# A change to a kernel

A Trainium2 kernel in Tile for eight cores. Each change is traced through the code before it is run; then its result is given, and at the end why.

## The inputs

From the reference program:

~~~python
kernel_name = 'mk_recurrent_d1_jaxref_r2_12dc44'
~~~

The reference program's inputs, by name, type and shape, before any split over the cores:

~~~text
L0_attn_x: bfloat16 [4, 1024, 1024]
L0_attn_qkv_w: bfloat16 [3072, 1024]
L0_attn_qkv_norm_w: bfloat16 [1024]
L0_attn_proj_w: bfloat16 [1024, 1024]
L0_attn_proj_norm_w: bfloat16 [1024]
L0_attn_norm_w: bfloat16 [1024]
L0_attn_s: bfloat16 [16]
L0_ffn_weight: bfloat16 [1024, 1024]
L0_ffn_bias: bfloat16 [1024]
~~~

## The kernel

This version passes the check below.

~~~python
import concourse.bass as bass
from concourse import mybir
from concourse.libnrt import (
    PhysicalAddress,
    get_dma_mask_from_physical,
    logical_to_physical_core_id,
)
from concourse.kernels.custom_comms.operand import DstId, remote_transfer
from concourse.masks import make_identity
F32 = mybir.dt.float32
BF = mybir.dt.bfloat16
U16 = mybir.dt.uint16
ALU = mybir.AluOpType
AF = mybir.ActivationFunctionType
AX = mybir.AxisListType
ET = mybir.EngineType
EPS32 = 1.1920928955078125e-07
NSTEP = 8
def input_shard_spec():
    hg = ("core_b", "hbm")
    return {
        "L0_attn_x": ("core_a", None, None),
        "L0_attn_proj_w": (hg, None),
        "L0_attn_norm_w": (hg,),
        "L0_attn_proj_norm_w": (hg,),
        "L0_attn_s": (hg,),
        "L0_ffn_weight": (hg, None),
        "L0_ffn_bias": (hg,),
    }
def _peers(arm):
    first = arm.logical - arm.logical % 8
    phys = [
        logical_to_physical_core_id(first + r, arm.node_id_4, trn_type="TRN2")
        for r in range(8)
    ]
    return arm.logical % 8, phys
def _split(me, dsts, total):
    per, taken, out = total // len(dsts), 0, {}
    for d in sorted(dsts, key=lambda d: bin(get_dma_mask_from_physical(me, d)).count("1")):
        free = get_dma_mask_from_physical(me, d) & ~taken
        mine = [e for e in range(16) if free >> e & 1][:per]
        assert len(mine) == per
        out[d] = sum(1 << e for e in mine)
        taken |= out[d]
    return [out[d] for d in dsts]
def kernel(tc, ins, outs):
    with tc.manual_schedule():
        _body(tc, ins, outs)
def _body(tc, ins, outs):
    nc = tc.nc
    x = ins["L0_attn_x"]
    qkv_w = ins["L0_attn_qkv_w"]
    proj_w = ins["L0_attn_proj_w"]
    ffn_w = ins["L0_ffn_weight"]
    out = outs[0]
    V, S, G, T = nc.vector, nc.scalar, nc.gpsimd, nc.tensor
    pools = []
    def pool(**kw):
        p = tc.tile_pool(**kw)
        pools.append(p)
        return p.__enter__()
    const = pool(name="const", bufs=1)
    wpool = pool(name="wpool", bufs=1)
    xin = pool(name="xin", bufs=1)
    hpool = pool(name="hpool", bufs=2)
    small = pool(name="small", bufs=4)
    zpool = pool(name="zpool", bufs=3)
    wkeep = pool(name="wkeep", bufs=1)
    wtmp_cm = tc.tile_pool(name="wtmp", bufs=1)
    wtmp = wtmp_cm.__enter__()
    psM = pool(name="psM", bufs=4, space=bass.MemoryType.PSUM)
    psS = pool(name="psS", bufs=2, space=bass.MemoryType.PSUM)
    psO = pool(name="psO", bufs=1, space=bass.MemoryType.PSUM)
    def sb(shape, dt=F32, name=None):
        return const.tile(shape, dt, name=name)
    wh = [[wtmp.tile([128, 1024], BF, name="wh%d_%d" % (j, i)) for i in range(2)] for j in range(3)]
    wn = {j: wkeep.tile([128, 2, 1024], BF, name="wn%d" % j) for j in (3, 4)}
    ffn_v = ffn_w[:, :].rearrange("(a p) d -> p a d", p=128)
    nc.scalar.dma_start(out=wn[3][:, 0, :], in_=ffn_v[:, 0, :])
    s_row = sb([1, 4], BF, "s_row")
    nc.scalar.dma_start(out=s_row[:], in_=ins["L0_attn_s"][:].unsqueeze(0))
    vec = sb([12, 128], BF, "vec")
    bias_bc = sb([128, 256], BF, "bias_bc")
    pid = nc.sync.partition_id()
    hg, bg = pid % 4, pid // 4
    xt = {}
    def load_x(rnd, bb):
        t = xin.tile([128, 1024], BF, name="xt%d" % bb)
        nc.sync.dma_start(out=t[:], in_=x[bb, bass.ds(hg * 128 + rnd * 512, 128), :])
        xt[rnd, bb] = t
    row0, row1 = hg * 256 + bg * 128, hg * 256 - bg * 128 + 128
    def load_qkv(j, i):
        row = row1 + j * 1024 if i else row0 + j * 1024
        nc.sync.dma_start(out=wh[j][i][:], in_=qkv_w[bass.ds(row, 128), :])
    load_x(0, 0)
    nc.sync.dma_start(out=wn[3][:, 1, :], in_=ffn_v[:, 1, :])
    load_x(0, 1)
    for j in range(3):
        load_qkv(j, 0)
    nc.sync.dma_start(out=vec[0:8, :], in_=ins["L0_attn_qkv_norm_w"][:].rearrange("(k p) -> k p", p=128))
    nc.sync.dma_start(out=vec[8:10, :], in_=ins["L0_attn_norm_w"][:].rearrange("(k p) -> k p", p=128))
    nc.sync.dma_start(out=vec[10:12, :], in_=ins["L0_attn_proj_norm_w"][:].rearrange("(k p) -> k p", p=128))
    nc.sync.dma_start(out=bias_bc[:], in_=ins["L0_ffn_bias"][:].partition_broadcast(128))
    bg_v = nc.vector.partition_id() // 4
    bg_s = nc.scalar.partition_id() // 4
    ones = sb([128, 128], F32, "ones")
    V.memset(ones[:], 1.0)
    onesb = sb([128, 128], BF, "onesb")
    V.memset(onesb[:], 1.0)
    mhalf = sb([128, 4], F32, "mhalf")
    V.memset(mhalf[:], -0.5)
    ident = sb([128, 128], BF, "ident")
    make_identity(nc, ident[:])
    iota_t = sb([128, 128], F32, "iota_t")
    G.iota(iota_t[:], pattern=[[1, 128]], base=0, channel_multiplier=0, allow_small_or_imprecise_dtypes=True)
    diff = sb([128, 128], F32, "diff")
    G.iota(diff[:], pattern=[[1, 128]], base=0, channel_multiplier=-1, allow_small_or_imprecise_dtypes=True)
    rev = sb([128, 1], F32, "rev")
    G.iota(rev[:], pattern=[[1, 1]], base=128, channel_multiplier=-1, allow_small_or_imprecise_dtypes=True)
    V.tensor_scalar(out=diff[:], in0=diff[:], scalar1=0.0, scalar2=None, op0=ALU.max)
    VP, SB = [], []
    for i in range(2):
        VP.append(sb([128, 2, 4, 64], BF, "VP%d" % i))
        t = sb([128, 2, 2, 128], BF, "SB%d" % i)
        G.memset(t[:], 0.0)
        SB.append(t)
    S32 = [sb([128, 2, 2, 64], F32, "S32_%d" % i) for i in range(2)]
    mall = [sb([128, 8, 2], F32, "mall%d" % i) for i in range(3)]
    hT = [[wpool.tile([128, 1028], BF, name="hT%d_%d" % (c, bb)) for bb in range(2)] for c in range(NSTEP)]
    LAST = NSTEP - 1
    yall = [sb([128, 4, 520], BF, "yall%d" % c) for c in range(LAST)]
    yl = [sb([128, 4, 264], BF, "yl%d" % bb) for bb in range(2)]
    dpool = pool(name="dpool", bufs=1, space=bass.MemoryType.DRAM)
    obuf = [dpool.tile([4, 128, 1024], BF, name="obuf%d" % c) for c in range(LAST - 1)]
    ol = [[sb([128, 8, 256], BF, "ol%d_%d" % (c, bb)) for bb in range(2)] for c in range(2)]
    groups = [list(range(8))]
    nsem = [3, 6, NSTEP + 1, NSTEP + 6, 4]
    col = tc.collective(
        replica_groups=groups, sems=sum(nsem),
        shared_outs=[t[:] for t in mall] + [t[:] for h in hT for t in h] + [t[:] for t in yall + yl + obuf + ol[0] + ol[1]])
    cc = col.__enter__()
    free_sems = list(cc.sems)
    def take(n):
        r = free_sems[:n]
        del free_sems[:n]
        return r
    sem_m = take(3)
    sem_h = take(6)
    sem_y = take(NSTEP + 1)
    sem_o = take(NSTEP + 4)
    sem_o6 = take(1)
    sem_o5 = take(1) + sem_o[LAST - 2:LAST - 1]
    slots = {"y": take(2), "o": take(2)}
    def m_key(i):
        return ("o", i - 6)
    def h_key(i):
        return ("y", i - 10)
    unsettled = {}
    def slot_of(key):
        (kind, i) = key
        ring = slots[kind]
        for k in [k for k in unsettled if k[0] == kind and (k[1] - i) % len(ring) == 0]:
            settle(k)
        return ring[i % len(ring)]
    def sent(key, slot, n, src):
        unsettled[key] = (slot, n, src)
    def settle(key):
        if key in unsettled:
            slot, n, src = unsettled.pop(key)
            cc.wait_inc(slot, n, acquire_for_writing=[src], block_collective=True)
    def mean_send(i, src):
        slot = slot_of(m_key(i))
        for arm in tc.SwitchCoreId([ET.Pool], n=256):
            r, phys = _peers(arm)
            tr = []
            for d, m in zip(phys, _split(phys[r], phys, 16)):
                pa = PhysicalAddress.from_phys(d)
                tr.append(remote_transfer(dst_ids=[DstId(rid=pa.rid, pnc=pa.pnc)], dma_engine_mask=m,
                                          remote_sem=sem_m[i].sem, src=src, dst=mall[i][:, r, :]))
            cc.remote_dma_fused(tr, local_sem=slot)
        sent(m_key(i), slot, 16, src)
        cc.wait_inc(sem_m[i], 16, acquire=[mall[i][:]])
    def group_send(key, src, dst_of, sem):
        slot = slot_of(key)
        for arm in tc.SwitchCoreId([ET.Pool], n=256):
            r, phys = _peers(arm)
            me, g0 = phys[r], r - r % 4
            dsts = phys[g0:g0 + 4]
            tr = []
            for d, m in zip(dsts, _split(me, dsts, 16)):
                pa = PhysicalAddress.from_phys(d)
                tr.append(remote_transfer(dst_ids=[DstId(rid=pa.rid, pnc=pa.pnc)], dma_engine_mask=m,
                                          remote_sem=sem.sem, src=src, dst=dst_of(r % 4)))
            cc.remote_dma_fused(tr, local_sem=slot)
        sent(key, slot, 16, src)
    def ln_stats(rnd, bb):
        st = small.tile([128, 2, 6], F32, name="st")
        for i in range(2):
            V.bn_stats(out=st[:, i, :], in_=xt[rnd, bb][:, i * 512:(i + 1) * 512])
        mv = small.tile([128, 2], F32, name="mv")
        V.bn_aggr(out=mv[:], in_=st[:])
        return (mv, *ln_tail(mv[:, 1:2], 1.0))
    def ln_tail(var, scale, eng=V):
        a = small.tile([128, 2], F32, name="xa")
        eng.tensor_scalar(out=a[:, 0:1], in0=var, scalar1=(1.0 + EPS32) * scale, scalar2=EPS32 * 1e-5, op0=ALU.mult, op1=ALU.add)
        eng.tensor_scalar(out=a[:, 1:2], in0=var, scalar1=scale, scalar2=1e-5, op0=ALU.mult, op1=ALU.add)
        ap = small.tile([128, 2], F32, name="xap")
        G.tensor_tensor(out=ap[:], in0=a[:], in1=mhalf[:, 0:2], op=ALU.pow)
        return a, ap
    def ln_sum_act(rnd, bb, eng):
        xv = xt[rnd, bb]
        mv = small.tile([128, 2], F32, name="mv")
        sums = small.tile([128, 2], F32, name="xsum")
        jv = new_z()[:, 0:4, :].rearrange("p k f -> p (k f)")
        S.activation(out=jv, in_=xv[:], func=AF.Copy, accum_out=sums[:, 0:1])
        eng.tensor_scalar(out=mv[:, 0:1], in0=sums[:, 0:1], scalar1=1.0 / 1024, scalar2=None, op0=ALU.mult)
        eng.tensor_scalar(out=mv[:, 1:2], in0=sums[:, 0:1], scalar1=-1.0 / 1024, scalar2=None, op0=ALU.mult)
        return mv, sums, jv
    def ln_sq_act(rnd, bb, mv, sums, jv):
        S.activation(out=jv, in_=xt[rnd, bb][:], func=AF.Square, bias=mv[:, 1:2], accum_out=sums[:, 1:2])
    def ln_ratio(stats, hs, part):
        mv, a, ap = stats
        if part == 0:
            ic = small.tile([128, 2], F32, name="xic")
            V.tensor_scalar(out=ic[:, 0:1], in0=ap[:, 1:2], scalar1=a[:, 0:1], scalar2=ap[:, 0:1], op0=ALU.mult, op1=ALU.mult)
            V.memset(hs[:, 1026:1028], 0.0)
            st_ic[0] = ic
        else:
            ic = st_ic[0]
            V.tensor_copy(out=hs[:, 1024:1025], in_=ic[:, 0:1])
            V.tensor_tensor(out=hs[:, 1025:1026], in0=ic[:, 0:1], in1=hs[:, 1024:1025], op=ALU.subtract)
    st_ic = {}
    def ln_apply(rnd, bb, stats, late=False):
        mv, a, ap = stats
        h = hpool.tile([128, 1024], BF, name="h")
        V.tensor_scalar(out=h[:], in0=xt[rnd, bb][:], scalar1=mv[:, 0:1], scalar2=ap[:, 0:1],
                        op0=ALU.subtract, op1=ALU.mult)
        hs = hpool.tile([128, 1028], BF, name="hsend")
        if not late:
            ln_ratio(stats, hs, 0)
            ln_ratio(stats, hs, 1)
        return h, hs
    def h_transpose(h):
        ps = psM.tile([128, 8, 128], BF, name="psT", tag="mm")
        for k in range(8):
            T.transpose(ps[:, k, :], h[:, k * 128:(k + 1) * 128], ident[:])
        return ps
    def send_h(i, rnd, bb, hs, lo=0, hi=1028):
        group_send(h_key(i), hs[:, lo:hi], lambda g: hT[g + 4 * rnd][bb][:, lo:hi], sem_h[i])
        cc.wait_inc(sem_h[i], 16, acquire=[hT[g + 4 * rnd][bb][:, lo:hi] for g in range(4)])
    wq = wpool.tile([128, 8, 256], BF, name="wq")
    wkv = wpool.tile([128, 8, 512], BF, name="wkv")
    wf = wpool.tile([128, 8, 256], BF, name="wf")
    wp = wpool.tile([128, 8, 256], BF, name="wp")
    wT = [wq[:], wkv[:, :, 0:256], wkv[:, :, 256:512], wf[:], wp[:]]
    wabs = {}
    def w_and(j):
        t = wkeep.tile([128, 1024], BF, name="wabs", bufs=3)
        src = wh[j][0][:] if j < 3 else wn[j][:, bass.ds(bg_v, 1), :].rearrange("p a d -> p (a d)")
        V.tensor_scalar(out=t[:].bitcast(U16), in0=src.bitcast(U16), scalar1=0x7FFF, scalar2=None, op0=ALU.bitwise_and)
        wabs[j] = t
    def w_sum(j, dst):
        for i in range(8):
            T.matmul(dst, lhsT=wabs[j][:, i * 128:(i + 1) * 128], rhs=onesb[:, 0:1], start=i == 0, stop=i == 7)
    def w_tr(j, a):
        ps = psM.tile([128, 8, 128], BF, name="psT", tag="mm")
        for k in range(8):
            src = wh[j][a] if j < 3 else wn[j][:, a, :]
            T.transpose(ps[:, k, :], src[:, k * 128:(k + 1) * 128], ident[:])
        return ps
    def half(t, i, eng):
        b = bg_s if eng is S else bg_v
        return t[:, :, bass.ds(b * -128 + 128 if i else b * 128, 128)]
    def w_ev(j, a, ps, eng):
        if j < 3:
            dst = half(wT[j], a, eng)
        else:
            dst = wT[j][:, :, a * 128:(a + 1) * 128]
        if eng is S:
            S.copy(out=dst, in_=ps[:])
        else:
            V.tensor_copy(out=dst, in_=ps[:])
    def z_act(z, w, inv):
        S.activation(out=z, in_=w, func=AF.Copy, scale=inv, bias=192.0)
    def z_dve(z, w, inv):
        V.tensor_scalar(out=z, in0=w, scalar1=inv, scalar2=192.0, op0=ALU.mult, op1=ALU.add)
    def z_low(z):
        V.tensor_scalar(out=z, in0=z, scalar1=-192.0, scalar2=-1.0, op0=ALU.add, op1=ALU.max)
    def z_high(w, z):
        V.tensor_scalar(out=w, in0=z, scalar1=1.0, scalar2=None, op0=ALU.min)
    def z_high_nw(w, z, nw):
        for k in range(8):
            V.tensor_scalar(out=w[:, k, :], in0=z[:, k, :], scalar1=1.0, scalar2=nw[:, k:k + 1], op0=ALU.min, op1=ALU.mult)
    def new_z():
        return zpool.tile([128, 8, 256], BF, name="z")
    def mean_in(i):
        tot = sb([128, 2], F32, "tot%d" % i)
        V.tensor_reduce(out=tot[:], in_=mall[i][:].rearrange("p r f -> p f r"), axis=AX.X, op=ALU.add)
        return tot
    st = {}
    def warm(n):
        for i in range(n):
            T.matmul(wps[:], lhsT=onesb[:], rhs=wn[3][:, 0, 0:256], start=True, stop=True)
    def htv(c, bb, k):
        return hT[c][bb][:, k * 128:(k + 1) * 128]
    def new_mm():
        return psM.tile([128, 2, 256], F32, name="mm", tag="mm")
    def qk_mm(c, j, ps, bb):
        for p in range(2):
            for k in range(8):
                T.matmul(ps[:, p, bb * 128:(bb + 1) * 128], lhsT=wT[j][:, k, p * 128:(p + 1) * 128],
                         rhs=htv(c, bb, k), start=k == 0, stop=k == 7)
    def q_ev(c, ps):
        qt = work.tile([128, 2, 256], BF, name="qt")
        S.copy(out=qt[:], in_=ps[:])
        if c == 0:
            ffn_ev(0, psf[0])
            ffn_ev(1, psf[1])
        ql = work.tile([128, 2, 2, 128], BF, name="ql")
        V.tensor_tensor(out=ql[:], in0=ps[:].rearrange("q p (b t) -> q p b t", b=2),
                        in1=lamq[:].unsqueeze(2).to_broadcast([128, 2, 2, 128]), op=ALU.mult)
        st["qt", c], st["ql", c] = qt, ql
    def k_ev(c, ps, bb=None):
        if not bb:
            st["kt", c] = work.tile([128, 2, 256], BF, name="kt")
        sl = slice(0, 256) if bb is None else slice(bb * 128, (bb + 1) * 128)
        S.copy(out=st["kt", c][:, :, sl], in_=ps[:, :, sl])
    def tok_mm(c, j, ps, bb, ks=range(8)):
        for k in ks:
            T.matmul(ps[:, bb, :], lhsT=htv(c, bb, k), rhs=wT[j][:, k, :], start=k == 0, stop=k == 7)
    def v_ev(c, ps, bb=None):
        vv = VP[c % 2][:].rearrange("q b h e -> q b (h e)")
        if bb is None:
            S.copy(out=vv, in_=ps[:])
        else:
            S.copy(out=vv[:, bb, :], in_=ps[:, bb, :])
    def scores(c, bbs=(0, 1)):
        last = c == NSTEP - 1
        qt, kt = st["qt", c], st["kt", c]
        nb = len(bbs)
        sps = [psS.tile([128, nb, 2, 128], F32, name="sc") for h in range(2)]
        for i, bb in enumerate(bbs):
            sl = slice(bb * 128, (bb + 1) * 128)
            for p in range(2):
                for h in range(2):
                    hs = slice(64 * h, 64 * h + 64)
                    T.matmul(sps[h][:, i, p, :], lhsT=kt[hs, p, sl], rhs=qt[hs, p, sl], start=True, stop=True)
        if not last:
            kps = [psM.tile([128, 2, 2, 64], BF, name="kps", tag="mm") for h in range(2)]
            for bb in bbs:
                for p in range(2):
                    for h in range(2):
                        hs = slice(64 * h, 64 * h + 64)
                        T.transpose(kps[h][:, bb, p, :], kt[hs, p, bb * 128:(bb + 1) * 128], ident[hs, hs])
        def masked():
            mv = mask[:].rearrange("q (p h) t -> q h p t", h=2)
            for h in range(2):
                pm = work.tile([128, nb, 2, 128], BF, name="pm%d" % nb, bufs=3)
                V.tensor_tensor(out=pm[:], in0=sps[h][:], in1=mv[:, h].unsqueeze(1).to_broadcast([128, nb, 2, 128]), op=ALU.mult)
                for i, bb in enumerate(bbs):
                    st["pr", bb, h] = pm[:, i]
        def decayed():
            kr = work.tile([128, 2, 4, 64], BF, name="kr")
            lv = lamr[:].rearrange("q (p h) -> q h p", h=2)
            for h in range(2):
                V.tensor_tensor(out=kr[:].rearrange("q b (p h) d -> q h b p d", h=2)[:, h], in0=kps[h][:],
                                in1=lv[:, h].unsqueeze(1).unsqueeze(3).to_broadcast([128, 2, 2, 64]), op=ALU.mult)
            st["kr"] = kr
        if c == 0:
            decayed()
        masked()
        if 0 < c < LAST:
            decayed()
    def ops_mm(c, bbs=(0, 1)):
        vp, sbd = VP[c % 2], SB[(c + 1) % 2]
        ql = st["ql", c]
        if c < LAST:
            ops = st["ops"] = psO.tile([128, 2, 2, 128], F32, name="ops")
            dst = {bb: [ops[:, p, bb, :] for p in range(2)] for bb in bbs}
        else:
            (bb,) = bbs
            st["ops", bb] = [psO.tile([128, 128], F32, name=n) for n in ("ops", "kvps")]
            dst = {bb: [t[:] for t in st["ops", bb]]}
        if c > 0:
            for bb in bbs:
                for p in range(2):
                    T.matmul(dst[bb][p], lhsT=sbd[:, bb, p, :], rhs=ql[:, p, bb, :],
                             start=c == LAST or (bb == 0 and p == 0), stop=False)
        for bb in bbs:
            for p in range(2):
                for h in range(2):
                    T.matmul(dst[bb][p][64 * h:64 * h + 64], lhsT=vp[:, bb, 2 * p + h, :],
                             rhs=st["pr", bb, h][:, p, :], start=c == 0,
                             stop=c in (0, LAST) or (bb == 1 and p == 1))
    def kv_mm(c):
        vp, kr = VP[c % 2], st["kr"]
        kvp = psO.tile([128, 2, 2, 64], F32, name="kvps")
        for bb in range(2):
            for p in range(2):
                for h in range(2):
                    T.matmul(kvp[64 * h:64 * h + 64, bb, p, :], lhsT=kr[:, bb, 2 * p + h, :],
                             rhs=vp[:, bb, 2 * p + h, :], start=True, stop=True)
        st["kvp"] = kvp
    def y_scale(c):
        ops = st["ops"]
        ysend = work.tile([128, 520], BF, name="ysend", bufs=3)
        sq = work.tile([128, 2, 2, 128], BF, name="sq")
        S.activation(out=sq[:], in_=ops[:], func=AF.Square)
        for p in range(2):
            V.tensor_scalar(out=ysend[:, p * 256:(p + 1) * 256], in0=ops[:, p, :, :].rearrange("q b t -> q (b t)"),
                            scalar1=nwy[:, p:p + 1], scalar2=None, op0=ALU.mult)
        st["ysend"], st["sq"] = ysend, sq
    def y_scale_last(bb):
        ysend = work.tile([128, 264], BF, name="ysl", bufs=2)
        sq = work.tile([128, 2, 128], BF, name="sql", bufs=2)
        for i in range(2):
            S.activation(out=sq[:, 1 - i, :], in_=st["ops", bb][1 - i][:], func=AF.Square)
            V.tensor_scalar(out=ysend[:, i * 128:(i + 1) * 128], in0=st["ops", bb][i][:], scalar1=nwy[:, i:i + 1],
                            scalar2=None, op0=ALU.mult)
        return ysend, sq
    def stats_last(bb, ysend, sq):
        sps = psM.tile([128, 2], F32, name="stl", tag="mm")
        for p in (1, 0):
            T.matmul(sps[:], lhsT=sq[:, p, :], rhs=stw[:, p, :], start=p == 1, stop=p == 0)
        V.tensor_scalar(out=ysend[:, 256:258], in0=sps[:], scalar1=cst[:, 0:1], scalar2=None, op0=ALU.add)
        V.scalar_tensor_tensor(out=ysend[:, 258:260], in0=sps[:], scalar=cst[:, 0:1], in1=ysend[:, 256:258],
                               op0=ALU.add, op1=ALU.subtract)
        V.memset(ysend[:, 260:264], 0.0)
        i = LAST + bb
        group_send(("y", i), ysend[:], lambda g: yl[bb][:, g, :], sem_y[i])
        cc.wait_inc(sem_y[i], 16, acquire=[yl[bb][:]])
    def kv_add(c):
        s_new, kvp = S32[c % 2], st["kvp"]
        if c == 0:
            V.tensor_copy(out=s_new[:], in_=kvp[:])
        else:
            V.tensor_tensor(out=s_new[:], in0=kvp[:], in1=st["dec"][:], op=ALU.add)
    def kv_post(c):
        s_new, sb_new = S32[c % 2], SB[c % 2]
        for hh in range(2):
            sl = slice(64 * hh, 64 * hh + 64)
            G.tensor_copy(out=sb_new[sl, :, :, 64 * hh:64 * hh + 64], in_=s_new[sl])
        dec = small.tile([128, 2, 2, 64], F32, name="dec", bufs=2)
        G.tensor_tensor(out=dec[:], in0=s_new[:], in1=lamT[:].unsqueeze(1).unsqueeze(3).to_broadcast([128, 2, 2, 64]),
                        op=ALU.mult)
        st["dec"] = dec
    def stats_mm(c):
        sq = st["sq"]
        sps = psS.tile([128, 2, 2], F32, name="sc")
        for bb in range(2):
            for p in range(2):
                T.matmul(sps[:, bb, :], lhsT=sq[:, p, bb, :], rhs=stw[:, p, :], start=p == 0, stop=p == 1)
        ys = st["ysend"][:, 512:520].rearrange("q (b l s) -> q b l s", b=2, l=2)
        V.tensor_scalar(out=ys[:, :, 0, :], in0=sps[:], scalar1=cst[:, 0:1], scalar2=None, op0=ALU.add)
        V.scalar_tensor_tensor(out=ys[:, :, 1, :], in0=sps[:], scalar=cst[:, 0:1], in1=ys[:, :, 0, :], op0=ALU.add, op1=ALU.subtract)
    def send_y(c):
        group_send(("y", c), st["ysend"][:], lambda g: yall[c][:, g, :], sem_y[c])
        cc.wait_inc(sem_y[c], 16, acquire=[yall[c][:]])
    gs = {}
    fs_of = {}
    def ffn_fs(c, eng):
        fs = small.tile([128, 2], F32, name="fs", bufs=6)
        for bb in range(2):
            eng.tensor_tensor(out=fs[:, bb:bb + 1], in0=hT[c][bb][:, 1024:1025], in1=hT[c][bb][:, 1025:1026], op=ALU.add)
        eng.tensor_tensor(out=fs[:], in0=fs[:], in1=meff[:, 1:2].to_broadcast([128, 2]), op=ALU.mult)
        return fs
    def ffn_ev(c, ps):
        fs = fs_of.pop(c) if c in fs_of else ffn_fs(c, V)
        zf = work.tile([128, 2, 256], F32, name="zf")
        for bb in range(2):
            V.scalar_tensor_tensor(out=zf[:, bb, :], in0=ps[:, bb, :], scalar=fs[:, bb:bb + 1], in1=bias_bc[:],
                                   op0=ALU.mult, op1=ALU.add)
        g = work.tile([128, 2, 256], BF, name="g", bufs=4)
        S.activation(out=g[:], in_=zf[:], func=AF.Silu)
        gs[c] = g
    def ffn_ev_last(bb, ps, fs, gl):
        zf = work.tile([128, 2, 256], F32, name="zf")[:, bb, :]
        V.scalar_tensor_tensor(out=zf, in0=ps[:, bb, :], scalar=fs[:, bb:bb + 1], in1=bias_bc[:],
                               op0=ALU.mult, op1=ALU.add)
        S.activation(out=gl[:, bb, :], in_=zf, func=AF.Silu)
    def rr_chain(ya, lo, nb):
        ss = small.tile([128, nb], F32, name="ss%d" % nb)
        V.tensor_reduce(out=ss[:], in_=ya[:, :, lo:lo + 4 * nb].rearrange("q g (b f) -> q b g f", b=nb), axis=AX.XY, op=ALU.add)
        r2 = small.tile([128, nb], F32, name="r2%d" % nb)
        G.tensor_tensor(out=r2[:], in0=ss[:], in1=mhalf[:, 0:nb], op=ALU.pow)
        return r2
    def proj_mm(c, bb, ps):
        ya = yall[c]
        for j in range(8):
            o = (j % 2) * 256 + bb * 128
            T.matmul(ps[:, bb, :], lhsT=ya[:, j // 2, o:o + 128], rhs=wT[4][:, j, :], start=j == 0, stop=j == 7)
    def proj_ev(c, ps, rr):
        g = gs[c]
        tmp = work.tile([128, 2, 256], BF, name="tmp")
        for bb in range(2):
            V.scalar_tensor_tensor(out=tmp[:, bb, :], in0=ps[:, bb, :], scalar=rr[:, bb:bb + 1], in1=g[:, bb, :],
                                   op0=ALU.mult, op1=ALU.mult)
        ob = work.tile([128, 2, 256], BF, name="ob", bufs=4)
        V.tensor_tensor(out=ob[:], in0=tmp[:], in1=xs[:, :, c, :], op=ALU.add)
        return ob
    def send_o(c, ob):
        slot = slot_of(("o", c))
        for arm in tc.SwitchCoreId([ET.Pool, ET.SP], n=256):
            r, phys = _peers(arm)
            pa = PhysicalAddress.from_phys(phys[0])
            (m,) = _split(phys[r], [phys[0]], 8)
            g0 = (r % 4) * 256
            cc.remote_dma_fused([remote_transfer(
                dst_ids=[DstId(rid=pa.rid, pnc=pa.pnc)], dma_engine_mask=m,
                remote_sem=(sem_o5[r // 4] if c == LAST - 2 else sem_o[c]).sem, src=ob[:],
                dst=obuf[c][2 * (r // 4):2 * (r // 4) + 2, :, g0:g0 + 256].rearrange("b p f -> p b f"))], local_sem=slot)
            if r == 0:
                if c == LAST - 2:
                    for bg in range(2):
                        cc.wait_inc(sem_o5[bg], 32, acquire=[obuf[c][2 * bg:2 * bg + 2]])
                        nc.sync.dma_start(out=out[2 * bg:2 * bg + 2, c * 128:(c + 1) * 128, :],
                                          in_=obuf[c][2 * bg:2 * bg + 2])
                else:
                    cc.wait_inc(sem_o[c], 64, acquire=[obuf[c][:]])
                    nc.sync.dma_start(out=out[:, c * 128:(c + 1) * 128, :], in_=obuf[c][:])
        sent(("o", c), slot, 8, ob[:])
    def proj_last(bb, nh=1):
        n = 256 // nh
        res = []
        for h in range(nh):
            ps = new_mm()
            for j in range(8):
                o = (j % 2) * 128
                T.matmul(ps[:, 0, 0:n], lhsT=yl[bb][:, j // 2, o:o + 128], rhs=wT[4][:, j, h * n:(h + 1) * n],
                         start=j == 0, stop=j == 7)
            res.append(ps[:, 0, 0:n])
        return res
    pending = []
    def out_batch(c, bb, ps, g, rr, later=False, mid=None):
        tmp = work.tile([128, 256], BF, name="tmpl")
        ob = work.tile([128, 256], BF, name="obl")
        n = 256 // len(ps)
        for h, p in enumerate(ps):
            sl = slice(h * n, (h + 1) * n)
            V.scalar_tensor_tensor(out=tmp[:, sl], in0=p, scalar=rr, in1=g[:, sl], op0=ALU.mult, op1=ALU.mult)
        if mid:
            mid()
        V.tensor_tensor(out=ob[:], in0=tmp[:], in1=xs[:, bb, c, :], op=ALU.add)
        i = LAST - 1 + 2 * (c - LAST + 1) + bb
        res = ol[c - LAST + 1][bb]
        slot = slot_of(("o", i))
        if c == LAST:
            sems = sem_o[LAST + 1 + 2 * bb:LAST + 3 + 2 * bb]
        else:
            sems = sem_o[LAST - 1 + bb:LAST + bb] + (sem_o6 if bb else [])
        nw = len(sems)
        def store():
            for w in range(nw):
                n = 8 // nw
                cc.wait_inc(sems[w], 8 * n, acquire=[res[:, n * w:n * w + n, :]])
                for bg in range(2 * w // nw, 2 * (w + 1) // nw):
                    nc.sync.dma_start(
                        out=out[2 * bg + bb, c * 128:(c + 1) * 128, :].rearrange("p (h f) -> p h f", h=4),
                        in_=res[:, 4 * bg:4 * bg + 4, :])
        for arm in tc.SwitchCoreId([ET.Pool, ET.SP], n=256):
            r, phys = _peers(arm)
            pa = PhysicalAddress.from_phys(phys[0])
            (m,) = _split(phys[r], [phys[0]], 8)
            cc.remote_dma_fused([remote_transfer(
                dst_ids=[DstId(rid=pa.rid, pnc=pa.pnc)], dma_engine_mask=m,
                remote_sem=sems[r * nw // 8].sem, src=ob[:], dst=res[:, r, :])], local_sem=slot)
            if r == 0:
                for f in pending:
                    f()
                if not later:
                    store()
        pending[:] = [store] if later else []
        sent(("o", i), slot, 8, ob[:])
    def proj_scale():
        tot = mean_in(2)
        V.tensor_scalar(out=meff[:, 2:3], in0=tot[:, 0:1], scalar1=1.0 / (1024 * 1024), scalar2=1e-5, op0=ALU.mult, op1=ALU.max)
        V.reciprocal(out=minv[:, 2:3], in_=meff[:, 2:3])
        G.tensor_scalar(out=cst[:, 1:2], in0=minv[:, 2:3], scalar1=minv[:, 2:3], scalar2=2.0 ** -10, op0=ALU.mult, op1=ALU.mult)
        G.tensor_scalar(out=nw2[:], in0=nw2[:], scalar1=cst[:, 1:2], scalar2=None, op0=ALU.mult)
        G.tensor_copy(out=stw[:, :, 0], in_=nw2[:])
        G.tensor_tensor(out=stw[:, :, 1], in0=nw2[:], in1=stw[:, :, 0], op=ALU.subtract)
        G.tensor_tensor(out=cst[:, 0:1], in0=cst[:, 0:1], in1=cst[:, 1:2], op=ALU.mult)
    def proj_tr():
        zp = new_z()
        st["zp"] = zp
        for a in range(2):
            z_act(zp[:, :, a * 128:(a + 1) * 128], w_tr(4, a)[:], minv[:, 2:3])
    def proj_quant():
        zp = st["zp"]
        z_low(zp[:, :, 0:256])
        z_high(wp[:], zp[:, :, 0:256])
    cps = psO.tile([128, 2, 2, 128], F32, name="ops")
    T.matmul(cps[:, 0, 0, 0:4], lhsT=onesb[0:1, :], rhs=s_row[:], start=True, stop=True)
    s_neg = sb([128, 4], F32, "s_neg")
    V.tensor_scalar(out=s_neg[:], in0=cps[:, 0, 0, 0:4], scalar1=-1.0, scalar2=None, op0=ALU.mult)
    sc_neg = sb([128, 2], F32, "sc_neg")
    sv = s_neg[:].rearrange("p (a b) -> p a b", b=2)
    V.tensor_copy(out=sc_neg[0:64, :], in_=sv[0:64, :, 0])
    V.tensor_copy(out=sc_neg[64:128, :], in_=sv[64:128, :, 1])
    lamq = sb([128, 2, 128], BF, "lamq")
    lamT = sb([128, 2], F32, "lamT")
    mask = sb([128, 4, 128], F32, "mask")
    lamr = sb([128, 4], F32, "lamr")
    wps = psS.tile([128, 256], F32, name="sc")
    pacc = psO.tile([128, 512], F32, name="kvps")
    meff = sb([128, 3], F32, "meff")
    minv = sb([128, 3], F32, "minv")
    msend = [sb([128, 2], F32, "msend%d" % i) for i in range(3)]
    part = sb([128, 8], F32, "part")
    for t in msend:
        V.memset(t[:], 0.0)
    f0 = w_tr(3, 0)
    w_ev(3, 0, f0, S)
    stx = small.tile([128, 2, 6], F32, name="st")
    for i in range(2):
        V.bn_stats(out=stx[:, i, :], in_=xt[0, 0][:, i * 512:(i + 1) * 512])
    w_and(3)
    mvx = small.tile([128, 2], F32, name="mv")
    V.bn_aggr(out=mvx[:], in_=stx[:])
    st00 = (mvx, *ln_tail(mvx[:, 1:2], 1.0))
    f1 = w_tr(3, 1)
    mv1, sum1, jv = ln_sum_act(0, 1, G)
    ln_sq_act(0, 1, mv1, sum1, jv)
    w_ev(3, 1, f1, S)
    w_sum(3, pacc[:, 3:4])
    V.tensor_copy(out=part[:, 3:4], in_=pacc[:, 3:4])
    T.matmul(cps[:, 0, 1, 8:9], lhsT=ones[:], rhs=part[:, 3:4], start=True, stop=True)
    V.tensor_copy(out=msend[1][:, 0:1], in_=cps[:, 0, 1, 8:9])
    mean_send(1, msend[1][:])
    qa = w_tr(0, 0)
    w_and(0)
    w_sum(0, pacc[:, 0:1])
    h00, hs00 = ln_apply(0, 0, st00, late=True)
    hps = []
    for i in range(2):
        ps = psM.tile([128, 4, 128], BF, name="psT", tag="mm")
        for k in range(4):
            T.transpose(ps[:, k, :], h00[:, (4 * i + k) * 128:(4 * i + k + 1) * 128], ident[:])
        hps.append(ps[:].rearrange("p k t -> p (k t)"))
    w_and(1)
    V.tensor_copy(out=hs00[:, 0:512], in_=hps[0])
    send_h(0, 0, 0, hs00, 0, 512)
    a1, ap1 = ln_tail(sum1[:, 1:2], 1.0 / 1024)
    w_and(2)
    totF = mean_in(1)
    V.tensor_scalar(out=minv[:, 1:2], in0=totF[:, 0:1], scalar1=1.0 / (1024 * 1024), scalar2=1e-10, op0=ALU.mult, op1=ALU.add)
    V.tensor_scalar(out=meff[:, 1:2], in0=totF[:, 0:1], scalar1=1.0 / (1024 * 1024), scalar2=None, op0=ALU.mult)
    V.reciprocal(out=minv[:, 1:2], in_=minv[:, 1:2])
    w_sum(1, pacc[:, 1:2])
    w_ev(0, 0, qa, S)
    ka = w_tr(1, 0)
    w_ev(1, 0, ka, S)
    w_sum(2, pacc[:, 2:3])
    warm(3)
    ln_ratio(st00, hs00, 0)
    V.tensor_copy(out=hs00[:, 512:1024], in_=hps[1])
    V.tensor_copy(out=part[:, 0:3], in_=pacc[:, 0:3])
    ln_ratio(st00, hs00, 1)
    send_h(1, 0, 0, hs00, 512, 1028)
    T.matmul(cps[:, 0, 1, 0:3], lhsT=ones[:], rhs=part[:, 0:3], start=True, stop=True)
    h01, hs01 = ln_apply(0, 1, (mv1, a1, ap1), late=True)
    V.tensor_reduce(out=msend[0][:, 0:1], in_=cps[:, 0, 1, 0:3], axis=AX.X, op=ALU.add)
    mean_send(0, msend[0][:])
    z = new_z()
    zf_ = z[:]
    def z_ffn(ks):
        z_dve(zf_[:, ks, :], wf[:, ks, :], minv[:, 1:2])
        z_low(zf_[:, ks, :])
        z_high(wf[:, ks, :], zf_[:, ks, :])
    z_ffn(slice(0, 2))
    warm(1)
    ln_ratio((mv1, a1, ap1), hs01, 0)
    hp = h_transpose(h01)
    vps = psS.tile([128, 12], BF, name="sc")
    T.transpose(vps[:], vec[:], ident[0:12, 0:12])
    vcol = sb([128, 12], F32, "vcol")
    S.copy(out=vcol[:], in_=vps[:])
    hpf = hp[:].rearrange("p k t -> p (k t)")
    S.copy(out=hs01[:, 0:512], in_=hpf[:, 0:512])
    send_h(2, 0, 1, hs01, 0, 512)
    S.copy(out=hs01[:, 512:1024], in_=hpf[:, 512:1024])
    ln_ratio((mv1, a1, ap1), hs01, 1)
    send_h(5, 0, 1, hs01, 512, 1028)
    z_ffn(slice(2, 4))
    z_ffn(slice(4, 8))
    va = w_tr(2, 0)
    w_ev(2, 0, va, S)
    nwq32, nwo32 = vcol[:, 0:8], vcol[:, 8:10]
    stw = sb([128, 2, 2], BF, "stw")
    nw2 = sb([128, 2], F32, "nw2")
    G.tensor_tensor(out=nw2[:], in0=nwo32, in1=nwo32, op=ALU.mult)
    G.tensor_scalar(out=nw2[:], in0=nw2[:], scalar1=EPS32, scalar2=None, op0=ALU.add)
    nwy = sb([128, 2], F32, "nwy")
    G.tensor_tensor(out=nwy[:], in0=nwo32, in1=vcol[:, 10:12], op=ALU.mult)
    cst = sb([128, 4], F32, "cst")
    gate = sb([1, 8], BF, "gate")
    gate32 = sb([1, 2], F32, "gate32")
    nc.sync.dma_start(out=gate32[:], in_=msend[1][0:1, :])
    load_qkv(0, 1)
    nc.sync.dma_start(out=gate[:, 0:2], in_=hs00[0:1, 1024:1026])
    load_qkv(1, 1)
    nc.sync.dma_start(out=gate[:, 2:4], in_=hs01[0:1, 512:514])
    load_qkv(2, 1)
    nc.sync.dma_start(out=wn[4][:], in_=proj_w[:, :].rearrange("(a p) d -> p a d", p=128))
    load_x(1, 1)
    load_x(1, 0)
    xs = wpool.tile([128, 2, NSTEP, 256], BF, name="xs")
    for bb in range(2):
        nc.sync.dma_start(out=xs[:, bb, :, :],
                          in_=x[bb].rearrange("(c p) d -> p c d", p=128)[:, :, bass.ds(hg * 256, 256)])
    def z_raw(z, j):
        z_dve(half(z, 0, V), half(wT[j], 0, V), minv[:, 0:1])
    def z_ps(z, ps):
        z_act(half(z, 1, S), ps[:], minv[:, 0:1])
    early = 4
    psf = {c: psS.tile([128, 2, 256], F32, name="sc") if c < 2 else new_mm() for c in range(early)}
    hi = range(4, 8)
    for ks in (range(2), range(2, 4)):
        for c in range(early):
            tok_mm(c, 3, psf[c], 0, ks)
    totA = mean_in(0)
    qb = w_tr(0, 1)
    V.tensor_scalar(out=meff[:, 0:1], in0=totA[:, 0:1], scalar1=1.0 / (3072 * 1024), scalar2=1e-5, op0=ALU.mult, op1=ALU.max)
    V.reciprocal(out=minv[:, 0:1], in_=meff[:, 0:1])
    m3 = sb([128, 1], F32, "m3")
    G.tensor_scalar(out=m3[:], in0=minv[:, 0:1], scalar1=minv[:, 0:1], scalar2=minv[:, 0:1], op0=ALU.mult, op1=ALU.mult)
    G.tensor_scalar(out=cst[:, 0:1], in0=m3[:], scalar1=m3[:, 0:1], scalar2=1e-6 * EPS32 * 64 * 1024 / 8, op0=ALU.mult, op1=ALU.mult)
    zq, zk, zv = new_z(), new_z(), new_z()
    z_raw(zq, 0)
    z_ps(zq, qb)
    kb = w_tr(1, 1)
    z_raw(zk, 1)
    z_ps(zk, kb)
    z_raw(zv, 2)
    z_low(zq[:])
    z_high_nw(wq[:], zq[:], nwq32)
    for c in range(early):
        tok_mm(c, 3, psf[c], 0, hi)
    z_low(zk[:])
    z_high_nw(wT[1], zk[:], nwq32)
    vb = w_tr(2, 1)
    z_ps(zv, vb)
    w_and(4)
    z_low(zv[:])
    for h in range(4):
        S.activation(out=mask[:, h, :], in_=diff[:], func=AF.Exp, scale=s_neg[:, h:h + 1])
    for p in range(2):
        S.activation(out=lamq[:, p, :], in_=iota_t[:], func=AF.Exp, scale=sc_neg[:, p:p + 1])
    S.activation(out=lamT[:], in_=sc_neg[:], func=AF.Exp, scale=128.0)
    S.activation(out=lamr[:], in_=s_neg[:], func=AF.Exp, scale=rev[:, 0:1])
    for c in range(early):
        fs_of[c] = ffn_fs(c, G)
    G.affine_select(out=mask[:], in_=mask[:], pattern=[[0, 4], [1, 128]], compare_op=ALU.is_ge,
                    fill=0.0, base=0, channel_multiplier=-1)
    for ks in (range(4), hi):
        for c in range(early):
            tok_mm(c, 3, psf[c], 1, ks)
    w_sum(4, pacc[:, 4:5])
    V.tensor_copy(out=part[:, 4:5], in_=pacc[:, 4:5])
    z_high_nw(wT[2], zv[:], nwq32)
    stx = {}
    sums = {bb: ln_sum_act(1, bb, G) for bb in (1, 0)}
    ln_sq_act(1, 1, *sums[1])
    wtmp_cm.__exit__(None, None, None)
    work = pool(name="work", bufs=2, reuse_waits="tile")
    psq = new_mm()
    qk_mm(0, 0, psq, 0)
    T.matmul(cps[:, 0, 1, 9:10], lhsT=ones[:], rhs=part[:, 4:5], start=True, stop=True)
    V.tensor_copy(out=msend[2][:, 0:1], in_=cps[:, 0, 1, 9:10])
    mean_send(2, msend[2][:])
    stx[1] = (sums[1][0], *ln_tail(sums[1][1][:, 1:2], 1.0 / 1024, G))
    qk_mm(0, 0, psq, 1)
    q_ev(0, psq)
    for c in range(LAST):
        psk = new_mm()
        qk_mm(c, 1, psk, 0)
        qk_mm(c, 1, psk, 1)
        k_ev(c, psk)
        if c == 0:
            ffn_ev(2, psf[2])
            ffn_ev(3, psf[3])
        psv = new_mm()
        tok_mm(c, 2, psv, 0)
        tok_mm(c, 2, psv, 1)
        v_ev(c, psv)
        if c == 0:
            proj_scale()
        scores(c)
        if c == 0:
            proj_tr()
            psq = new_mm()
            qk_mm(1, 0, psq, 0)
        else:
            rr = rr_chain(yall[c - 1], 512, 2)
            if c < early:
                psq = new_mm()
                qk_mm(c + 1, 0, psq, 0)
                qk_mm(c + 1, 0, psq, 1)
            else:
                psp = new_mm()
                proj_mm(c - 1, 0, psp)
                proj_mm(c - 1, 1, psp)
        if c < 2:
            for k in ((0, 1), (2, 5))[c]:
                settle(h_key(k))
            h, hs = ln_apply(1, 1 - c, stx[1 - c])
        ops_mm(c)
        kv_mm(c)
        y_scale(c)
        if c == 0:
            ln_sq_act(1, 0, *sums[0])
            stx[0] = (sums[0][0], *ln_tail(sums[0][1][:, 1:2], 1.0 / 1024, G))
        kv_add(c)
        if c == 0:
            qk_mm(1, 0, psq, 1)
        elif c < early:
            psp = new_mm()
            proj_mm(c - 1, 0, psp)
        else:
            psq = new_mm()
            qk_mm(c + 1, 0, psq, 0)
        stats_mm(c)
        send_y(c)
        if 0 < c < early:
            q_ev(c + 1, psq)
            proj_mm(c - 1, 1, psp)
        elif c >= early:
            qk_mm(c + 1, 0, psq, 1)
        kv_post(c)
        if c >= early:
            send_o(c - 1, proj_ev(c - 1, psp, rr))
        if c == 0 or c >= early:
            q_ev(c + 1, psq)
        if c < 2:
            hp = h_transpose(h)
            S.copy(out=hs[:, 0:1024], in_=hp[:].rearrange("p k t -> p (k t)"))
        if 0 < c < early:
            ob = proj_ev(c - 1, psp, rr)
        if c < 2:
            send_h(3 + c, 1, 1 - c, hs)
        if 0 < c < early:
            send_o(c - 1, ob)
        if c == 0:
            proj_quant()
        if c >= early:
            psf[c] = new_mm()
            fs_of[c] = ffn_fs(c, G)
            tok_mm(c, 3, psf[c], 0)
            tok_mm(c, 3, psf[c], 1)
            if c < LAST - 1:
                ffn_ev(c, psf[c])
    c = LAST
    fs = ffn_fs(c, G)
    gl = work.tile([128, 2, 256], BF, name="gl", bufs=1)
    def attn_in(bb):
        psk = new_mm()
        qk_mm(c, 1, psk, bb)
        k_ev(c, psk, bb)
    def attn_v(bb):
        psv = new_mm()
        tok_mm(c, 2, psv, bb)
        v_ev(c, psv, bb)
    attn_in(0)
    ffn_ev(c - 1, psf[c - 1])
    attn_v(0)
    rr6 = rr_chain(yall[c - 1], 512, 2)
    psp = new_mm()
    proj_mm(c - 1, 0, psp)
    scores(c, (0,))
    out_batch(c - 1, 0, [psp[:, 0, :]], gs[c - 1][:, 0, :], rr6[:, 0:1], later=True)
    attn_in(1)
    ops_mm(c, (0,))
    yq = y_scale_last(0)
    attn_v(1)
    stats_last(0, *yq)
    scores(c, (1,))
    psp = new_mm()
    proj_mm(c - 1, 1, psp)
    ops_mm(c, (1,))
    yq = y_scale_last(1)
    psz = [new_mm() for bb in range(2)]
    tok_mm(c, 3, psz[0], 0, range(4))
    stats_last(1, *yq)
    nc.sync.dma_start(out=gate[:, 4:6], in_=yq[0][0:1, 256:258])
    out_batch(c - 1, 1, [psp[:, 1, :]], gs[c - 1][:, 1, :], rr6[:, 1:2])
    tok_mm(c, 3, psz[0], 0, range(4, 8))
    rr = rr_chain(yl[0], 256, 1)
    ffn_ev_last(0, psz[0], fs, gl)
    psl = proj_last(0)
    tok_mm(c, 3, psz[1], 1)
    r1 = []
    def mid():
        r1.append(rr_chain(yl[1], 256, 1))
        ffn_ev_last(1, psz[1], fs, gl)
    out_batch(c, 0, psl, gl[:, 0, :], rr[:, 0:1], mid=mid)
    rr = r1[0]
    psl = proj_last(1, 2)
    out_batch(c, 1, psl, gl[:, 1, :], rr[:, 0:1])
    for key in list(unsettled):
        settle(key)
    col.__exit__(None, None, None)
    for p in reversed(pools):
        p.__exit__(None, None, None)
~~~

## The check

Each version is built for the chip and then run in the instruction-level simulator with its race detector on. The run must end, and the outputs must be finite and agree with the reference within bounds. A version can fail by a data race, a semaphore race, a deadlock, NaN or inf, wrong values, a read of memory that it has not written, or a refusal by the build. The simulator fills memory that was never written with NaN and refuses most reads of bytes that still belong to an earlier tile. Tile gives a tile its slot at its first write; tiles of one tag take their slots in the order in which the code first writes them, while other ready work may be reordered; a deadlock over slots is found when the kernel is built.

## Change 1, to the kernel above

~~~diff
--- before.py
+++ after.py
@@ -538,9 +538,9 @@
         for h, p in enumerate(ps):
             sl = slice(h * n, (h + 1) * n)
             V.scalar_tensor_tensor(out=tmp[:, sl], in0=p, scalar=rr, in1=g[:, sl], op0=ALU.mult, op1=ALU.mult)
+        (G if mid else V).tensor_tensor(out=ob[:], in0=tmp[:], in1=xs[:, bb, c, :], op=ALU.add)
         if mid:
             mid()
-        V.tensor_tensor(out=ob[:], in0=tmp[:], in1=xs[:, bb, c, :], op=ALU.add)
         i = LAST - 1 + 2 * (c - LAST + 1) + bb
         res = ol[c - LAST + 1][bb]
         slot = slot_of(("o", i))
~~~

### Trace

1. The diff has one hunk, in `out_batch`. The add `ob = tmp + xs[:, bb, c, :]` moves from after `mid()` to before it. Its engine becomes Pool when `mid` is set and stays Vector otherwise. It touches tags `tmpl` and `obl` (pool `work`, bufs=2), `xs`, and the order on the Vector and Pool queues. No semaphore count, PSUM tile or shape changes.

2. Which calls change? There are four: (c=6, bb=0), (6, 1), (7, 0) and (7, 1), with i = 6 + 2*(c-6) + bb = 6, 7, 8, 9. Only i=8 passes `mid=mid`. For the other three `mid` is None, so the add stays on Vector in the same place. The change is therefore confined to i=8.

3. Is the operand set legal on Pool? `ob`, `tmp` and `xs[:, 0, 7, :]` are all SBUF bf16 [128, 256]. The Trainium skill's PSUM page bars GpSimd from PSUM, but the PSUM operand `p` is read only by the `scalar_tensor_tensor`, which stays on Vector. The add is elementwise, so each core stays on its own 16 partitions. It is legal.

4. Are the inputs written? `len(ps)` is 1, so n=256 and one Vector instruction fills all of `tmp` before the add. `xs` was filled by the two loads from `x[bb]`. Both are dependencies on tiles, across engines, which Tile covers with semaphores. The arithmetic is the same add, so the values do not move.

5. Does `mid()` form a cycle with the moved add? It issues `V.tensor_reduce` on `yl[1]`, then `G.tensor_tensor` pow into `r2`, then a Vector `zf` and a Scalar Silu. Pool now holds add(ob8), pow. The add needs tmp8, which needs `psl`, `rr` from `yl[0]` and `gl[:, 0, :]`, all issued earlier. Nothing in tmp8 needs the later pow. The data dependencies are acyclic.

6. What about the slot of ob8? `obl` has two buffers, so ob6 and ob7 hold them and ob8 needs the bytes of ob6. ob6 is the source of a remote DMA, recorded by `sent(("o", i), slot, 8, ob[:])`. It is handed back by `cc.wait_inc(slot, n, acquire_for_writing=[src], block_collective=True)` in `settle`.

7. Where is `settle(("o", 6))` called? The `o` ring has two entries. `slot_of(("o", 7))` settles key 5, since (5-7)%2 is 0 while (6-7)%2 is 1. `slot_of(("o", 8))` settles key 6. The `y` sends in `stats_last` settle only `y` keys. So the first settle of ob6 is the line `slot = slot_of(("o", i))` in the i=8 call, textually after the add that writes ob8.

8. How did the earlier order live with that? There the ob8 write was on Vector. Vector could stand at the add while Pool went on: pow (whose reduce is before the add on Vector), then the settle wait, which frees ob6 and lets Vector write. The settle needs only the 8 local increments of send 6, already issued. The waiter and the releaser were on different queues.

9. And now? The sends are issued under `SwitchCoreId([ET.Pool, ET.SP])`, and the wait that blocks the collective plausibly belongs to the same Pool stream. The printed code does not name the engine. With the add on Pool, Pool stands at add(ob8), waiting for ob6 to be released, and the releasing wait lies behind it on the same queue. The body runs under `tc.manual_schedule()`, which suggests written order per engine. Pool then waits on itself: pow, settle and send 8 never issue.

10. Does anything close that? If ready work on Pool may pass the blocked add, the settle needs nothing from ob8 and can go first, which would save the version. The same applies if the wait sits on another engine. Neither is decided by printed lines. For i=9 the write of ob9 stays on Vector and ob7 is settled by `slot_of(("o", 9))` on the old pattern.

11. Remaining places: the PSUM `mm` tiles and the `tmpl` reuse have the same accessors as before, since tmp6 was last read by the i=6 add on Vector. `zf` and `ss1`/`r21` are untouched.

12. Weighing: values, legality and data order hold. The one fault found is the slot of `obl`: the third `ob` is written on Pool ahead of the Pool wait that frees the first. The forecast is a deadlock over that slot, found at build. The reserve is that the wait's engine and any reordering are not shown.

Verdict before the run: it deadlocks (chance of passing: 42 in 100).

### Result

The version deadlocked.

~~~text
concourse.bass_interp.DeadlockException: Deadlock detected!
Tile obl_9691 (needed by I-9693, InstTensorTensor from kernel.py::541) is waiting for a slot of tag 'obl' (without tag= or offset=, a tile's tag is its name) of pool 'work' (bufs=2); all of that tag's slots are held by obl_8303, obl_9177.
If the tiles on a line above must be live at the same time, raise bufs= for their tag or give some of them another tag.
Core 0, ins I-9697, InstTensorTensor from kernel.py::485 deadlocked waiting for instruction I-9693, InstTensorTensor from kernel.py::541 to start in instruction I-9697
Core 0, ins I-9701, InstRemoteWaitInc from kernel.py::170 deadlocked waiting for instruction I-9697, InstTensorTensor from kernel.py::485 to start in instruction I-9701
Core 0, ins I-9702, BassTileSwitchBlock from kernel.py::560 deadlocked waiting for instruction I-9693, InstTensorTensor from kernel.py::541 to complete in instruction I-9702
Core 0, ins I-9702, BassTileSwitchBlock from kernel.py::560 deadlocked waiting for instruction I-9701, InstRemoteWaitInc from kernel.py::170 to start in instruction I-9702
Core 0, ins I-10107, InstTensorScalarPtr from kernel.py::540 deadlocked waiting for instruction I-9697, InstTensorTensor from kernel.py::485 to complete in instruction I-10107
Core 0, ins I-10108, InstTensorScalarPtr from kernel.py::540 deadlocked waiting for instruction I-9697, InstTensorTensor from kernel.py::485 to complete in instruction I-10108
Core 0, ins I-10108, InstTensorScalarPtr from kernel.py::540 deadlocked waiting for instruction I-10107, InstTensorScalarPtr from kernel.py::540 to start in instruction I-10108
Core 0, ins I-10109, InstTensorTensor from kernel.py::541 deadlocked waiting for instruction I-10108, InstTensorScalarPtr from kernel.py::540 to complete in instruction I-10109
Core 0, ins I-10109, InstTensorTensor from kernel.py::541 deadlocked waiting for instruction I-10107, InstTensorScalarPtr from kernel.py::540 to complete in instruction I-10109
[cut]
~~~

## Trying a fix

Step 9 found it: I-9693 (line 541) needs a third `obl` slot while obl_8303 and obl_9177 hold both; I-9701, the line-170 wait, stands behind pow I-9697 (line 485), behind I-9693 on Pool. The repair must settle send 6 before the add; hoisting `slot_of` needs no extra buffer.

~~~diff
--- before.py
+++ after.py
@@ -539,10 +539,10 @@
             sl = slice(h * n, (h + 1) * n)
             V.scalar_tensor_tensor(out=tmp[:, sl], in0=p, scalar=rr, in1=g[:, sl], op0=ALU.mult, op1=ALU.mult)
+        i = LAST - 1 + 2 * (c - LAST + 1) + bb
+        slot = slot_of(("o", i))
         (G if mid else V).tensor_tensor(out=ob[:], in0=tmp[:], in1=xs[:, bb, c, :], op=ALU.add)
         if mid:
             mid()
-        i = LAST - 1 + 2 * (c - LAST + 1) + bb
         res = ol[c - LAST + 1][bb]
-        slot = slot_of(("o", i))
         if c == LAST:
             sems = sem_o[LAST + 1 + 2 * bb:LAST + 3 + 2 * bb]
~~~

The Pool wait for send 6 now precedes the Pool add and the pow. It needs only the 8 local increments of a send already issued, so the slot of obl_8303 comes free. The other three calls settle the same keys in the same order, with no new Pool work between. Buffers and counts stay the same. The remaining risk is a race or second slot wait that the deadlock hid, which looks small. Chance of passing: 90 in 100.

The patched version passed the check.

The pass confirms that settling send 6 before the Pool add removes the cycle, and that the deadlock hid no second fault that the check finds; it was not run on a chip. The patch cures the fault with two slots, and the add stays on Pool ahead of `mid()`. It changes an order: in the passing kernel the pow of `mid()` stood before the Pool wait for send 6, and now it stands behind it. The "must" in the try holds only for two slots: a third `obl` slot, if it fits in SBUF, would also let the add start.

## Why change 1 failed

`cc.wait_inc` with `block_collective=True` runs as a Pool wait. A Pool instruction that needs the buffer which this wait frees must therefore come after it on Pool; the slot rule and the settle arithmetic supply that link, for which the printed part of the message has no line. Before the change the add followed `mid()` on Vector, so the pow and the wait could proceed while Vector stood.

On a chip. The build stops while the instructions are being ordered, so no program exists and nothing reaches a chip.

The trace in hindsight. The forecast was right, and by the real cause. Steps 6 to 9 decided it, and they hold.

Step 9 left the engine of the wait as "plausibly belongs to the same Pool stream". It does, because `block_collective=True` makes it a Pool wait. Step 10 left open whether Pool work could pass the blocked add. The message closes that: the pow waits for the add to start, and the wait for the pow to start.

The patched version fits this: with the wait ahead of the add, two slots are enough.

To carry over. When an instruction that first writes a rotating send buffer moves to Pool, check whether the `wait_inc` with `block_collective=True` that frees that tag's oldest slot comes later on Pool. If it does, count the slots against the buffers live by then, and where they fall short, bring the wait ahead of the write or add a slot. Make the same check for a write on another engine when Pool work ahead of that wait depends on it, directly or through that engine's order.
